# A change to a kernel

A Trainium2 kernel in raw Bass. Each change is traced through the code before it is run; then its result is given, and at the end why.

## The inputs

From the reference program:

~~~python
kernel_name = 'mk_xattn_seq_d2_seqx_r4_68b0c5'
~~~

The reference program's inputs, by name, type and shape:

~~~text
x: float32 [32, 128, 1024]
ctx_4096: float32 [32, 128, 1024]
L0_xattn_wq_rgb: float32 [128, 128]
L0_xattn_wk_rgb: float32 [128, 128]
L0_xattn_wv_rgb: float32 [128, 128]
L0_xattn_wq_point: float32 [128, 128]
L0_xattn_wk_point: float32 [128, 128]
L0_xattn_wv_point: float32 [128, 128]
L0_xattn_proj_r2p: float32 [128, 128]
L0_xattn_proj_p2r: float32 [128, 128]
L1_xattn_Wq: float32 [128, 128]
L1_xattn_bq: float32 [128]
L1_xattn_Wk: float32 [128, 128]
L1_xattn_bk: float32 [128]
L1_xattn_Wv: float32 [128, 128]
L1_xattn_bv: float32 [128]
L1_xattn_Wo: float32 [128, 128]
L1_xattn_bo: float32 [128]
L1_xattn_gn_w: float32 [128]
L1_xattn_gn_b: float32 [128]
~~~

## The kernel

This version passes the check below. Parts that the changes do not touch are left out, as marked.

~~~python
import concourse.bass as bass
from concourse import mybir
from concourse.alu_op_type import AluOpType as ALU
from contextlib import ExitStack
B, C, N, H = 32, 128, 1024, 8
EPS = 1e-5
PAIRS = B // 2
CH = N // C
HC = CH // 2
HALF = N // 2
QUADS = 4
H64 = C // 2
W32 = 32
TB = 4
PIECES = 4
# ... lines 16 to 19 left out
def cross_attention_pair_kernel(nc, x, y, weights, vectors, quad_rows, consts, out):
# ... lines 21 to 24 left out
    with ctx:
        def sb(name, shape, dt=f32):
            return ctx.enter_context(nc.sbuf_tensor(name, shape, dt))
        def pb(name, shape):
            return ctx.enter_context(nc.psum_tensor(name, shape, f32))
        def sem(name):
            return ctx.enter_context(nc.semaphore(name))
# ... lines 32 to 37 left out
        ident = cst[:, 0:C]
# ... lines 39 to 41 left out
        zero_eps = cst[:, k0:k0 + 4]
# ... lines 43 to 50 left out
        raw = [sb(f"raw{n}", [C, 2, N]) for n in range(4)]
        y_blocks = [sb(f"y_blocks{n}", [C, QUADS, N // QUADS]) for n in range(4)]
# ... lines 53 to 58 left out
        sk = sb("sk", [C, 2, C])
        smax = sb("smax", [C, 6])
        ssum = sb("ssum", [C, 6])
        sinv = sb("sinv", [C, 6])
# ... lines 63 to 69 stand in the diff
        cshift = [sb(f"cshift{n}", [C, 2]) for n in range(2)]
        pq_hi = [sb(f"pq_hi{n}", [C, 2, 2, C], f32r) for n in range(2)]
# ... lines 72 to 81 stand in the diff
        nscale = sb("nscale", [C, 2])
        nbias = sb("nbias", [C, 2])
        res = [sb(f"res{n}", [C, N]) for n in range(4)]
        tpx = [pb(f"tpx{n}", [C, HC, C]) for n in range(2)]
        gacc = pb("gacc", [C, HALF])
        mid = pb("mid", [C, 2, HALF])
        mid0, mid1 = mid[:, 0, :], mid[:, 1, :]
        stat = pb("stat", [C, HALF])
# ... lines 90 to 98 stand in the diff
        y_in = [sem(f"y_in{n}") for n in range(4)]
        blocks_in = [sem(f"blocks_in{n}") for n in range(4)]
        x_half_in = [sem(f"x_half_in{n}") for n in range(2)]
        y_half_in = [sem(f"y_half_in{n}") for n in range(2)]
        stored = [sem(f"stored{n}") for n in range(4)]
        prepared = sem("prepared")
        attn_zero = sem("attn_zero")
# ... lines 106 to 112 stand in the diff
        gram_ready = sem("gram_ready")
        u12_done = sem("u12_done")
        u3_done = sem("u3_done")
        u12_ready = sem("u12_ready")
# ... lines 117 to 139 left out
        split_hi = sem("split_hi")
        split_lo = sem("split_lo")
        o_done = sem("o_done")
        o_out = sem("o_out")
# ... lines 144 to 153 stand in the diff
        norm_ready = sem("norm_ready")
        normed = sem("normed")
        last_normed = sem("last_normed")
        def steps(eng, step):
# ... lines 158 to 164 left out
        BOTH = slice(0, 2)
        block = ctx.enter_context(nc.Block())
        @block.sync
        def _(sp):
            def load_x(h, n):
                sp.dma_start(raw[n][:, 0, :], x[4 * h + n]).then_inc(x_in[n], 16)
            def load_y(h, n):
                sp.dma_start(raw[n][:, 1, :], y[4 * h + n]).then_inc(y_in[n], 16)
            def load_blocks(h, n):
                blocks = y[4 * h + n].rearrange("(i c) (a m) -> i a c m", c=W32, a=QUADS)
                for i in range(QUADS):
                    sp.dma_start(y_blocks[n][:, i, :], blocks[i]).then_inc(blocks_in[n], 16)
            sp.dma_start(cst[:, :], consts).then_inc(consts_in, 16)
            for i in range(2):
                cols = slice(HALF * i, HALF * (i + 1))
                sp.dma_start(raw[0][:, 0, cols], x[0][:, cols]).then_inc(x_half_in[i], 16)
                sp.dma_start(raw[0][:, 1, cols], y[0][:, cols]).then_inc(y_half_in[i], 16)
            load_x(0, 1)
            load_y(0, 1)
            sp.dma_start(vec[:, :], vectors).then_inc(weights_in, 16)
            sp.dma_start(quad[:, :, :], quad_rows).then_inc(weights_in, 16)
            sp.dma_start(wt[:, :, :], weights).then_inc(weights_in, 16)
# ... lines 187 to 198 stand in the diff
                sp.wait_ge(split_lo, 2 * n + 2)
# ... lines 200 to 215 stand in the diff
                    if b == 1:
                        sp.wait_ge(last_normed, 2)
# ... lines 218 to 229 stand in the diff
                step(i, 0, True, True, True)
                step(i, 1, True, True, True)
            last = PAIRS // 2 - 1
            step(last, 0, True, True, True, refill=False)
            step(last, 1, True, True, True, refill=False)
            step(last + 1, 0, False, True, True)
            step(last + 1, 1, False, False, True)
            for n in range(4):
                sp.wait_ge(stored[n], 16 * (B // 4 + 1))
        @block.tensor
        def _(pe):
# ... lines 241 to 246 stand in the diff
            pe.wait_ge(ones_set, TB)
            def x_transpose(h, u, b, i):
                slot = 2 * u + b
                n = 2 * (4 * h + slot) + i
                if i == 0:
                    pe.wait_ge(x_in[slot], 16 * (h + 1))
                pe.wait_ge(xt_ready, n - 1)
                chunks = raw[slot][:, 0, :].rearrange("c (r m) -> c m r", m=CH)
# ... lines 255 to 281 stand in the diff
                if begin == 0 and end == CH:
                    pe.wait_ge(xt_ready, 2 * n + 2)
                    pe.wait_ge(yt_ready, 2 * n + 2)
                elif begin % HC == 0:
                    pe.wait_ge(xt_ready, 2 * n + begin // HC + 1)
                    pe.wait_ge(yt_ready, 2 * n + begin // HC + 1)
                if begin == 0 and not (isinstance(n, int) and n < 1):
                    pe.wait_ge(gram_ready, n)
                for c in range(begin, end):
                    mm = pe.matmul(gacc[:, 0:2 * C + 1], t[slot][:, c, C:2 * C], t[slot][:, c, :],
                                   start=(c == 0), stop=(c == CH - 1))
                if end == CH:
                    mm.then_inc(gram_done, 1)
            def out_half(h, u, b, half, last=False):
                bank = o_last[b][half] if last else oacc[half]
                slot = 2 * u + b
# ... lines 298 to 305 left out
                cols = slice(half * HALF, (half + 1) * HALF)
# ... lines 307 to 312 left out
                for s in range(2):
                    mm = pe.matmul(bank[:, :], pq_lo[u][:, b, s, :], xy_hi[slot][:, s, cols],
                                   start=False, stop=(s == 1))
                mm.then_inc(o_done, 1)
            def group_moments(p, bs=BOTH):
                pe.wait_ge(mom_ready, p + 1 + bs.start)
                pe.matmul(stat_mb[:, :, bs], mean_w, mom[:, :, bs], start=True, stop=True).then_inc(stat_done, 1)
            def u_products(p):
# ... lines 321 to 327 left out
                for a in range(2):
                    dst = mid0[:, a * 2 * C:(a + 1) * 2 * C]
                    mm = pe.matmul(dst, gram[:, a, 0:C], wt[:, 0:2, :], start=True, stop=True)
                mm.then_inc(u12_done, 1)
                for a in range(2):
                    mm = pe.matmul(mid1[:, a * C:(a + 1) * C], gram[:, a, C:2 * C], w("kT"), start=True, stop=True)
                mm.then_inc(u3_done, 1)
            def scores(p):
# ... lines 336 to 351 left out
                for j in range(4):
                    q = slice(W32 * j, W32 * (j + 1))
                    s3 = mid0[q, 4 * W32:6 * W32]
                    mm = pe.matmul(s3, w("bq_rows")[:, q], sk[:, :, q], start=False, stop=True)
                mm.then_inc(scores_done, 1)
            def z_operands(p):
                pe.wait_ge(attn_ready, p + 1)
            def z_products(p):
                for s in range(3):
                    for r in range(2):
                        i, a, name = ((0, s, "vp"), (1, s, "vr"))[r] if s < 2 else (2, r, "oT")
                        for g in range(2):
                            k = g ^ r
                            rows, cols = slice(H64 * g, H64 * (g + 1)), slice(H64 * k, H64 * (k + 1))
                            mm = pe.matmul(mid[cols, g, s * C:(s + 1) * C], attn[rows, 2 * i + a, :], w(name)[rows, :],
                                           start=True, stop=True, tile_position=(H64 * g, H64 * k))
                mm.then_inc(z_done, 1)
            def m_products(p, last):
# ... lines 370 to 372 left out
                pe.matmul(mid1[:, 0:2 * C], w("ppT"), z[:, 0, 0:2, :], start=True, stop=True)
                pe.matmul(mid1[:, 2 * C:4 * C], w_rot[:, 0, :], z[:, 1, 0:2, :], start=True, stop=True).then_inc(m12_done, 1)
                pe.matmul(mid0[:, 0:C], w("v"), z[:, 0, 2, :], start=True, stop=True)
                pe.matmul(mid0[:, C:2 * C], w_rot[:, 1, :], z[:, 1, 2, :], start=True, stop=True).then_inc(m3_done, 1)
                pe.wait_ge(abv_ready, p + 1)
                pe.matmul(mid0[:, 2 * C:2 * C + 2], w("oT"), abv[:, :], start=True, stop=True)\
                    .then_inc(wo_abv_done, 1)
            def pq_products(p):
                pe.wait_ge(n_ready, p + 1)
                for a in range(2):
                    for s in range(2):
                        k = 2 * a + s
                        mm = pe.matmul(mid1[:, k * C:(k + 1) * C], nmat[:, 1 - s, a, :], nmat[:, 2, a, :],
                                       start=True, stop=True)
                mm.then_inc(pq_done, 1)
# ... lines 388 to 445 stand in the diff
                    out_half(h - 1, u, 1, 1, True)
                    group_moments(p - 2, slice(1, 2))
            steps(pe, step)
        @block.scalar
        def _(act):
            def xt_out(h, u, b, i):
                slot = 2 * u + b
                n = 4 * h + slot
                act.wait_ge(x_transposed, 2 * n + i + 1)
                if i == 0 and not (isinstance(n, int) and n < TB):
                    act.wait_ge(gram_done, n - TB + 1)
                act.activation(t[slot][:, HC * i:HC * (i + 1), 0:C], tpx[i][:, :, :], ACT.Copy)\
                    .then_inc(xt_ready, 1)
            def keys_times_sums(p):
                if isinstance(p, int) and p < 1:
# ... lines 461 to 464 left out
                for a in range(2):
                    last = act.activation(sk[:, a, :], w("kT"), ACT.Copy, scale=gram[:, a, 2 * C:2 * C + 1])
                last.then_inc(sk_ready, 1)
            def norm_scale(p):
# ... lines 469 to 476 left out
            def u12_out(p):
                act.wait_ge(u12_done, p + 1)
                act.activation(u12[:, :, :, :], mid0[:, :], ACT.Copy).then_inc(u12_ready, 1)
            def exponent(p):
                act.wait_ge(shifted, p + 1)
                act.activation(probs[:, :, :], sc[:, :, :], ACT.Exp).then_inc(exp_ready, 1)
            def z_out_last(p):
                act.wait_ge(z_done, p + 1)
                bank = mid[:, 0, 0:3 * C].rearrange("p (s c) -> p s c", c=C)
                act.activation(z[0:H64, 0, :, :], bank[0:H64, :, :], ACT.Copy)
                act.activation(z[H64:C, 1, :, :], bank[H64:C, :, :], ACT.Copy).then_inc(z_ready, 1)
            def z_out(p):
                act.wait_ge(z_done, p + 1)
                act.activation(z[0:H64, :, :, :], mid[0:H64, :, 0:3 * C].rearrange("p r (s c) -> p r s c", c=C), ACT.Copy)
                act.activation(z[H64:C, :, :, :], mid[H64:C, ::-1, 0:3 * C].rearrange("p r (s c) -> p r s c", c=C),
                               ACT.Copy).then_inc(z_ready, 1)
            def pq_high(p, parity):
                act.wait_ge(pq_done, p + 1)
                act.activation(pq_hi[parity][:, :, :, :], mid1[:, :], ACT.Copy).then_inc(pqhi_ready, 1)
            def gram_out(p, b):
                n = 2 * p + b
                act.wait_ge(gram_done, n + 1)
                if b == 0 and not (isinstance(p, int) and p < 1):
                    act.wait_ge(u3_done, p)
                    act.wait_ge(u3_ready, p)
                    act.wait_ge(sk_ready, p)
                act.activation(gram[:, b, :], gacc[:, 0:2 * C + 1], ACT.Copy).then_inc(gram_ready, 1)
            def split_high(h, u, b, s, back):
                slot = 2 * u + b
# ... lines 506 to 513 left out
            def out_to_sbuf(h, u, b, half):
                n = 4 * h + 2 * u + b
                act.wait_ge(o_done, 2 * n + half + 1)
                if half == 0:
                    act.wait_ge(stored[2 * u + b], 16 * (h + 1))
                act.activation(res[2 * u + b][:, half * HALF:(half + 1) * HALF], oacc[half][:, :], ACT.Copy)\
                    .then_inc(o_out, 1)
            def normalise_last(h, u, b, halves):
                act.wait_ge(norm_ready, 2 * h + u + 2 + b)
                act.wait_ge(stored[2 * u + b], 16 * (h + 1))
                for half in halves:
                    last = act.activation(res[2 * u + b][:, half * HALF:(half + 1) * HALF], o_last[b][half][:, :],
                                          ACT.Identity, bias=nbias[:, b:b + 1], scale=nscale[:, b:b + 1])
                last.then_inc(normed, 1)
            def normalise(h, u, b):
# ... lines 529 to 534 stand in the diff
                    xt_out(h, u, 0, 0)
                    xt_out(h, u, 0, 1)
                    split_high(h, u, 0, 0, back)
                    xt_out(h, u, 1, 0)
                    split_high(h, u, 0, 1, back)
# ... lines 540 to 602 stand in the diff
        @block.vector
        def _(dve):
            dve.memset(warm[:, :], 0.0).then_inc(warm_set, 1)
            dve.memset(attn[:, :, :], 0.0).then_inc(attn_zero, 1)
# ... lines 607 to 609 left out
            dve.memset(gate[:, 2:3], 0.0).then_inc(normed, 2)
            dve.memset(gate[:, 8:9], 0.0).then_inc(x_in[0], 16)
            dve.memset(gate[:, 9:10], 0.0).then_inc(y_in[0], 16)
            dve.memset(gate[:, 7:8], 0.0).then_inc(norm_ready, 1)
            for n in range(4):
                dve.memset(gate[:, 3 + n:4 + n], 0.0).then_inc(stored[n], 16)
            dve.wait_ge(attn_zero, 1)
            def prepare():
# ... lines 618 to 620 left out
                dve.tensor_scalar(w("qpT"), w("qpT"), s0, None, ALU.mult).then_inc(prepared, 1)
                dve.tensor_scalar(w("qrT"), w("qrT"), s0, None, ALU.mult).then_inc(prepared, 1)
                dve.tensor_scalar(w("qT"), w("qT"), s1, None, ALU.mult).then_inc(prepared, 1)
                dve.tensor_scalar(w("bq_rows"), w("bq_rows"), s1, None, ALU.mult).then_inc(prepared, 1)
                dve.tensor_scalar(nbq[:, :], col("bq"), s1 * N, None, ALU.mult).then_inc(prepared, 1)
                dve.tensor_copy(mask6[:, 0:4, :], other_head.unsqueeze(1).broadcast_to([C, 4, W32]))
                dve.wait_ge(prepared, 5)
                for a in range(2):
                    last = dve.scalar_tensor_tensor(out=mask6[:, 4 + a, :], in0=bk32, scalar=nbq[:, :],
# ... lines 630 to 644 stand in the diff
                dst = t[slot][:, HC * i:HC * (i + 1), C:2 * C].rearrange("p m (i c) -> p m i c", c=W32)
                dve.transpose(dst, blocks[:, HC * i:HC * (i + 1)]).then_inc(yt_ready, 1)
            def pq_low(p, parity):
                dve.wait_ge(pqhi_ready, p + 1)
                dve.tensor_tensor(pq_lo[parity][:, :, :, :].rearrange("p a s c -> p (a s c)"), mid1[:, :],
                                  pq_hi[parity][:, :, :, :].rearrange("p a s c -> p (a s c)").bitcast(f32),
                                  ALU.subtract).then_inc(pqlo_ready, 1)
            def half_stats(h, u, b, half):
                n = 4 * h + 2 * u + b
                dve.wait_ge(o_out, 2 * n + half + 3)
                dve.bn_stats(hstat[:, b, half, :], res[2 * u + b][:, half * HALF:(half + 1) * HALF])\
                    .then_inc(hstat_ready, 1)
# ... lines 657 to 659 left out
            def half_moments(p, bs=BOTH):
                dve.wait_ge(hstat_ready, 4 * p + 2 * bs.stop)
                dve.memset(gate[:, 0:1], 0.0)
                for b in range(bs.start, bs.stop):
                    dve.bn_aggr(pstat[:, b, :], hstat[:, b, :, :]).then_inc(pstat_ready, 1)
            def partition_moments(p, u, bs=BOTH):
# ... lines 666 to 694 stand in the diff
                    dve.wait_ge(normed, 2 * p + 1)
                    dve.wait_ge(last_normed, 1)
                dve.tensor_scalar(nscale[:, b:b + 1], rstd[:, b:b + 1], col("gn_w"), None, ALU.mult)\
                    .then_inc(nscale_ready, 1)
                dve.wait_ge(nscale_ready, p + 1 + b)
                dve.scalar_tensor_tensor(out=nbias[:, b:b + 1], in0=cmu[:, b:b + 1], scalar=nscale[:, b:b + 1],
                                         in1=col("gn_b"), op0=ALU.mult, op1=ALU.add).then_inc(norm_ready, 1)
            def z_out_last(p):
                dve.wait_ge(z_done, p + 1)
                bank = mid[:, 1, 0:3 * C].rearrange("p (s c) -> p s c", c=C)
                dve.tensor_copy(z[0:H64, 1, :, :], bank[0:H64, :, :])
                dve.tensor_copy(z[H64:C, 0, :, :], bank[H64:C, :, :]).then_inc(z_bank1_ready, 1)
            def normalise_last(h, u, b, half):
                dve.wait_ge(norm_ready, 2 * h + u + 2 + b)
                dve.wait_ge(stored[2 * u + b], 16 * (h + 1))
                dve.tensor_scalar(res[2 * u + b][:, half * HALF:(half + 1) * HALF], o_last[b][half][:, :],
                                  nscale[:, b:b + 1], nbias[:, b:b + 1], ALU.mult, ALU.add).then_inc(last_normed, 1)
            def normalise(h, u, b):
                dve.wait_ge(norm_ready, 2 * h + u + 2)
                dve.tensor_scalar(res[2 * u + b][:, :], res[2 * u + b][:, :], nscale[:, b:b + 1], nbias[:, b:b + 1],
                                  ALU.mult, ALU.add).then_inc(last_normed, 1)
            def u3_out(p):
                dve.wait_ge(u3_done, p + 1)
                for a in range(2):
                    last = dve.scalar_tensor_tensor(out=u3[:, a, :], in0=w("bk_rows"),
                                                    scalar=gram[:, a, 2 * C:2 * C + 1],
                                                    in1=mid1[:, a * C:(a + 1) * C], op0=ALU.mult, op1=ALU.add)
                last.then_inc(u3_ready, 1)
            def shift_scores(p):
                dve.wait_ge(scores_done, p + 1)
                dve.tensor_tensor(sc[:, :, :], sc[:, :, :], mask6[:, :, :], ALU.add).then_inc(masked, 1)
                dve.wait_ge(masked, p + 1)
                dve.tensor_reduce(smax[:, :], sc[:, :, :], AX.X, ALU.max).then_inc(max_ready, 1)
                dve.wait_ge(max_ready, p + 1)
                dve.tensor_tensor(sc[:, :, :], sc[:, :, :], smax[:, :].unsqueeze(2).broadcast_to([C, 6, W32]),
                                  ALU.subtract).then_inc(shifted, 1)
            def softmax_out(p):
# ... lines 732 to 742 left out
                for j in range(QUADS):
                    q = slice(W32 * j, W32 * (j + 1))
                    half = slice(W32 * (j % 2), W32 * (j % 2 + 1))
                    last = dve.tensor_tensor(attn[q, :, half], probs[q, :, :],
# ... lines 747 to 750 left out
            def n12_out(p):
                dve.wait_ge(m12_done, p + 1)
                dve.tensor_tensor(nmat[:, 0:2, :, :].rearrange("p i a c -> p (i a) c"),
                                  mid1[:, :].rearrange("p (i c) -> p i c", c=C),
                                  ident.unsqueeze(1).broadcast_to([C, 4, C]), ALU.add)
            def n3_out(p):
                dve.wait_ge(m3_done, p + 1)
                dve.wait_ge(wo_abv_done, p + 1)
                dve.tensor_tensor(nmat[:, 2, :, :], mid0[:, 0:2 * C].rearrange("p (i c) -> p i c", c=C),
                                  ident.unsqueeze(1).broadcast_to([C, 2, C]), ALU.add).then_inc(n_ready, 1)
            def c_out(p, parity):
                dve.wait_ge(wo_abv_done, p + 1)
                dve.tensor_scalar(cshift[parity][:, :], mid0[:, 2 * C:2 * C + 2], col("bo"), None, ALU.add)\
                    .then_inc(c_ready, 1)
            def step(h, u, front, middle, back):
                p = 2 * h + u
# ... lines 767 to 829 stand in the diff
        @block.gpsimd
        def _(pool):
            pool.wait_ge(consts_in, 16)
            def split_low(h, u, b, s):
                slot = 2 * u + b
                pool.wait_ge(split_hi, 2 * (4 * h + slot) + s + 1)
                for c in range(PIECES):
                    cols = slice(c * N // PIECES, (c + 1) * N // PIECES)
                    piece = pool.tensor_tensor(xy_lo[slot][:, s, cols], raw[slot][:, s, cols],
                                               xy_hi[slot][:, s, cols].bitcast(f32), ALU.subtract)
                piece.then_inc(split_lo, 1)
            def deviation(p, bs=BOTH):
                pool.wait_ge(var_ready, p + 1 + bs.start)
                pool.tensor_tensor(rstd[:, bs], var[:, bs], neg_half[:, bs], ALU.pow).then_inc(rstd_ready, 1)
# ... lines 844 to 889 left out
~~~

## The check

Each version is built for the chip and then run in the instruction-level simulator with its race detector on. The run must end, and the outputs must be finite and agree with the reference within bounds. A version can fail by a data race, a semaphore race, a deadlock, NaN or inf, wrong values, a read of memory that it has not written, or a refusal by the build. The simulator fills memory that was never written with NaN and refuses most reads of bytes that still belong to an earlier tile.

## Change 1, to the kernel above

~~~diff
--- before.py
+++ after.py
@@ -63,7 +63,6 @@
         attn = sb("attn", [C, 6, H64])
         warm = sb("warm", [C, 4 * C])
         abv_m = sb("abv_m", [C, 2, W32])
-        abv_s = sb("abv_s", [C, 2])
         abv = sb("abv", [C, 2])
         z = sb("z", [C, 2, 3, C])
         nmat = sb("nmat", [C, 3, 2, C])
@@ -72,10 +71,7 @@
         pq_lo = [sb(f"pq_lo{n}", [C, 2, 2, C], f32r) for n in range(2)]
         gate = sb("gate", [1, 10])
         hstat = sb("hstat", [C, 2, 2, 6])
-        pstat = sb("pstat", [C, 2, 2])
         mom = sb("mom", [C, 2, 2])
-        gmom = sb("gmom", [C, 2, 2])
-        neg_var = sb("neg_var", [C, 2])
         var = sb("var", [C, 2])
         rstd = sb("rstd", [C, 2])
         cmu = sb("cmu", [C, 2])
@@ -90,9 +86,12 @@
         sc = mid0[:, 0:6 * W32].rearrange("p (i c) -> p i c", c=W32)
         probs = mid0[:, 6 * W32:12 * W32].rearrange("p (i c) -> p i c", c=W32)
         stat_mb = stat[:, 0:4].rearrange("p (m b) -> p m b", b=2)
+        pstat = stat[:, 8:12].rearrange("p (b m) -> p b m", m=2)
+        mean_s, square_s, abv_s = stat[:, 16:18], stat[:, 24:26], stat[:, 32:34]
+        gsquare, gvar = stat[:, 40:42], stat[:, 48:50]
         oacc = [pb(f"oacc{n}", [C, HALF]) for n in range(2)]
         o_last = [oacc, [gacc, mid1]]
-        y_first = [oacc, [mid0, mid1]]
+        y_early = [oacc, [mid0, mid1], oacc, oacc]
         consts_in = sem("consts_in")
         weights_in = sem("weights_in")
         x_in = [sem(f"x_in{n}") for n in range(4)]
@@ -106,7 +105,7 @@
         warm_set = sem("warm_set")
         ones_set = sem("ones_set")
         x_transposed = sem("x_transposed")
-        y_first_done = sem("y_first_done")
+        y_early_done = sem("y_early_done")
         xt_ready = sem("xt_ready")
         yt_ready = sem("yt_ready")
         gram_done = sem("gram_done")
@@ -144,10 +143,11 @@
         hstat_ready = sem("hstat_ready")
         pstat_ready = sem("pstat_ready")
         mean_ready = sem("mean_ready")
+        square_ready = sem("square_ready")
         mom_ready = sem("mom_ready")
         stat_done = sem("stat_done")
-        gmom_ready = sem("gmom_ready")
-        neg_var_ready = sem("neg_var_ready")
+        gsquare_ready = sem("gsquare_ready")
+        gvar_ready = sem("gvar_ready")
         var_ready = sem("var_ready")
         rstd_ready = sem("rstd_ready")
         nscale_ready = sem("nscale_ready")
@@ -187,12 +187,11 @@
             k = WNAMES.index("prT")
             sp.dma_start(w_rot[0:H64, :, :], weights[H64:C, k:k + 2, :]).then_inc(weights_in, 16)
             sp.dma_start(w_rot[H64:C, :, :], weights[0:H64, k:k + 2, :]).then_inc(weights_in, 16)
-            load_x(0, 2)
-            load_blocks(0, 2)
-            load_x(0, 3)
-            load_blocks(0, 3)
-            load_y(0, 2)
-            load_y(0, 3)
+            for n in range(2, 4):
+                load_x(0, n)
+                load_y(0, n)
+            for n in range(2):
+                load_blocks(1, n)
             def refill_slot(h, u, b, first):
                 n = 4 * h + 2 * u + b
                 sp.wait_ge(split_hi, 2 * n + 2)
@@ -200,16 +199,17 @@
                 sp.wait_ge(x_transposed, 2 * n + 2)
                 load_x(h + 1, 2 * u + b)
                 if first:
-                    sp.wait_ge(y_first_done, 2 * b + 2)
+                    sp.wait_ge(y_early_done, 2 * n + 2)
+                    load_y(h + 1, 2 * u + b)
+                    if u == 1:
+                        load_blocks(h + 1, 2 * u + b)
                 else:
                     sp.wait_ge(yt_ready, 2 * n + 2)
-                load_blocks(h + 1, 2 * u + b)
-                load_y(h + 1, 2 * u + b)
-            def store(h, u, b, front, middle):
+                    load_blocks(h + 1, 2 * u + b)
+                    load_y(h + 1, 2 * u + b)
+            def store(h, u, b, middle):
                 q = 4 * h + 2 * u + b - 4
-                if front:
-                    sp.wait_ge(normed, q + 3)
-                elif middle:
+                if middle:
                     sp.wait_ge((normed, last_normed)[b], (q + 3, 1)[b])
                 else:
                     sp.wait_ge(normed, q + 2)
@@ -218,12 +218,11 @@
                 sp.dma_start(out[q], res[2 * u + b][:, :]).then_inc(stored[2 * u + b], 16)
             def step(h, u, front, middle, back, refill=True):
                 if front and refill:
-                    refill_slot(h, u, 0, not middle)
-                if back:
-                    store(h, u, 0, front, middle)
-                    store(h, u, 1, front, middle)
-                if front and refill:
-                    refill_slot(h, u, 1, not middle)
+                    for b in range(2):
+                        refill_slot(h, u, b, isinstance(h, int) and h == 0)
+                if back and not front:
+                    store(h, u, 0, middle)
+                    store(h, u, 1, middle)
             step(0, 0, True, False, False)
             step(0, 1, True, True, False)
             with sp.Fori(1, PAIRS // 2 - 1) as i:
@@ -241,6 +240,9 @@
             def warm_up():
                 for k in range(WARM):
                     pe.matmul(oacc[0][:, 0:3 * C], warm[:, 0:C], warm[:, C:4 * C], start=True, stop=True)
+            def keep_warm(count):
+                for k in range(count):
+                    pe.matmul(tpx[0][:, 0, :], warm[:, 0:C], warm[:, C:2 * C], start=True, stop=True)
             pe.wait_ge(warm_set, 1)
             warm_up()
             pe.wait_ge(consts_in, 16)
@@ -255,27 +257,29 @@
                 for c in range(HC):
                     mm = pe.transpose(tpx[i][:, c, :], chunks[:, HC * i + c], ident)
                 mm.then_inc(x_transposed, 1)
-            def x_transpose_first(b, i):
-                if b == 0:
+            def x_transpose_early(n, i):
+                if n == 0:
                     pe.wait_ge(x_half_in[i], 16)
-                else:
-                    if i == 0:
-                        pe.wait_ge(x_in[1], 16)
-                    pe.wait_ge(xt_ready, i + 1)
+                elif i == 0:
+                    pe.wait_ge(x_in[n], 16)
+                if n > 0:
+                    pe.wait_ge(xt_ready, 2 * n - 1 + i)
                 for c in range(HC):
                     cols = slice((HC * i + c) * C, (HC * i + c + 1) * C)
-                    mm = pe.transpose(tpx[i][:, c, :], raw[b][:, 0, cols], ident)
+                    mm = pe.transpose(tpx[i][:, c, :], raw[n][:, 0, cols], ident)
                 mm.then_inc(x_transposed, 1)
-            def y_transpose_first(b, i):
-                if b == 0:
+            def y_transpose_early(n, i):
+                if n == 0:
                     pe.wait_ge(y_half_in[i], 16)
                 elif i == 0:
-                    pe.wait_ge(y_in[1], 16)
-                bank = y_first[b][i][:, :].rearrange("p (c r) -> p c r", r=C)
+                    pe.wait_ge(y_in[n], 16)
+                if n > 1:
+                    pe.wait_ge(yt_ready, (1, 5)[n - 2] + i)
+                bank = y_early[n][i][:, :].rearrange("p (c r) -> p c r", r=C)
                 for c in range(HC):
                     cols = slice((HC * i + c) * C, (HC * i + c + 1) * C)
-                    mm = pe.transpose(bank[:, c, :], raw[b][:, 1, cols], ident)
-                mm.then_inc(y_first_done, 1)
+                    mm = pe.transpose(bank[:, c, :], raw[n][:, 1, cols], ident)
+                mm.then_inc(y_early_done, 1)
             def gram_chunks(h, u, b, begin, end):
                 slot = 2 * u + b
                 n = 4 * h + slot
@@ -388,58 +392,75 @@
             def step(h, u, front, middle, back):
                 p = 2 * h + u
                 if front and not middle:
-                    x_transpose_first(0, 0)
-                    y_transpose_first(0, 0)
-                    x_transpose_first(0, 1)
-                    y_transpose_first(0, 1)
+                    x_transpose_early(0, 0)
+                    y_transpose_early(0, 0)
+                    x_transpose_early(0, 1)
+                    y_transpose_early(0, 1)
                     gram_chunks(h, u, 0, 0, 4)
-                    x_transpose_first(1, 0)
-                    y_transpose_first(1, 0)
+                    x_transpose_early(1, 0)
+                    y_transpose_early(1, 0)
                     gram_chunks(h, u, 0, 4, 8)
-                    x_transpose_first(1, 1)
-                    y_transpose_first(1, 1)
+                    x_transpose_early(1, 1)
+                    y_transpose_early(1, 1)
                     gram_chunks(h, u, 1, 0, 8)
-                if front and middle:
+                elif front and not back:
+                    x_transpose_early(2, 0)
+                    x_transpose_early(2, 1)
+                    y_transpose_early(2, 0)
+                    y_transpose_early(2, 1)
+                    u_products(p - 1)
+                    gram_chunks(h, u, 0, 0, 4)
+                    scores(p - 1)
+                    gram_chunks(h, u, 0, 4, 8)
+                    x_transpose_early(3, 0)
+                    x_transpose_early(3, 1)
+                    y_transpose_early(3, 0)
+                    y_transpose_early(3, 1)
+                    z_operands(p - 1)
+                    z_products(p - 1)
+                    gram_chunks(h, u, 1, 0, 4)
+                    m_products(p - 1, False)
+                    gram_chunks(h, u, 1, 4, 6)
+                    pq_products(p - 1)
+                    gram_chunks(h, u, 1, 6, 8)
+                elif front:
                     x_transpose(h, u, 0, 0)
                     x_transpose(h, u, 0, 1)
-                if middle:
                     u_products(p - 1)
-                if back and (front or middle):
                     out_half(h - 1, u, 0, 0)
-                if back and front:
                     out_half(h - 1, u, 0, 1)
-                if middle:
                     scores(p - 1)
-                if back and middle and not front:
+                    out_half(h - 1, u, 1, 0)
+                    out_half(h - 1, u, 1, 1)
+                    x_transpose(h, u, 1, 0)
+                    gram_chunks(h, u, 0, 0, 3)
+                    z_operands(p - 1)
+                    gram_chunks(h, u, 0, 3, 4)
+                    z_products(p - 1)
+                    gram_chunks(h, u, 0, 4, 8)
+                    x_transpose(h, u, 1, 1)
+                    group_moments(p - 2)
+                    m_products(p - 1, False)
+                    gram_chunks(h, u, 1, 0, 4)
+                    pq_products(p - 1)
+                    gram_chunks(h, u, 1, 4, 8)
+                elif middle:
+                    u_products(p - 1)
+                    out_half(h - 1, u, 0, 0)
+                    scores(p - 1)
                     out_half(h - 1, u, 0, 1)
                     out_half(h - 1, u, 1, 0)
                     out_half(h - 1, u, 1, 1)
                     z_operands(p - 1)
-                if back and front:
-                    out_half(h - 1, u, 1, 0)
-                    out_half(h - 1, u, 1, 1)
-                if front and middle:
-                    x_transpose(h, u, 1, 0)
-                    gram_chunks(h, u, 0, 0, 3)
-                    z_operands(p - 1)
-                    gram_chunks(h, u, 0, 3, 4)
-                if middle:
                     z_products(p - 1)
-                if front and middle:
-                    gram_chunks(h, u, 0, 4, 8)
-                    x_transpose(h, u, 1, 1)
-                if middle:
-                    m_products(p - 1, not front)
-                if back and (front or middle):
-                    group_moments(p - 2)
-                if front and middle:
-                    gram_chunks(h, u, 1, 0, 4)
-                if middle:
+                    keep_warm(4)
+                    m_products(p - 1, True)
+                    keep_warm(2)
                     pq_products(p - 1)
-                if front and middle:
-                    gram_chunks(h, u, 1, 4, 8)
-                if back and not front and not middle:
+                    keep_warm(2)
+                else:
                     out_half(h - 1, u, 0, 0, True)
+                    group_moments(p - 3)
                     out_half(h - 1, u, 0, 1, True)
                     out_half(h - 1, u, 1, 0, True)
                     group_moments(p - 2, slice(0, 1))
@@ -529,6 +550,10 @@
                 act.wait_ge(norm_ready, 2 * h + u + 2)
                 act.activation(res[2 * u + b][:, :], res[2 * u + b][:, :], ACT.Identity,
                                bias=nbias[:, b:b + 1], scale=nscale[:, b:b + 1]).then_inc(normed, 1)
+            def store(h, u, b):
+                q = 4 * h + 2 * u + b - 4
+                act.wait_ge(normed, q + 3)
+                act.dma_start(out[q], res[2 * u + b][:, :]).then_inc(stored[2 * u + b], 16)
             def step(h, u, front, middle, back):
                 p = 2 * h + u
                 if front and not middle:
@@ -540,63 +565,62 @@
                     gram_out(p, 0)
                     xt_out(h, u, 1, 1)
                     split_high(h, u, 1, 0, back)
+                    split_high(h, u, 1, 1, back)
                     gram_out(p, 1)
                     keys_times_sums(p)
-                if middle:
+                elif front and not back:
+                    xt_out(h, u, 0, 0)
+                    xt_out(h, u, 0, 1)
                     u12_out(p - 1)
-                if front and middle:
+                    split_high(h, u, 0, 0, back)
+                    exponent(p - 1)
+                    gram_out(p, 0)
+                    xt_out(h, u, 1, 0)
+                    xt_out(h, u, 1, 1)
+                    z_out(p - 1)
+                    split_high(h, u, 0, 1, back)
+                    split_high(h, u, 1, 0, back)
+                    pq_high(p - 1, 1 - u)
+                    gram_out(p, 1)
+                    keys_times_sums(p)
+                    split_high(h, u, 1, 1, back)
+                elif front:
+                    u12_out(p - 1)
                     xt_out(h, u, 0, 0)
-                if back and (front or middle):
                     out_to_sbuf(h - 1, u, 0, 0)
-                if front and middle:
                     xt_out(h, u, 0, 1)
-                if front and middle and not back:
-                    split_high(h, 0, 1, 1, False)
-                if back and front:
                     out_to_sbuf(h - 1, u, 0, 1)
                     split_high(h, u, 0, 0, back)
-                if middle:
                     exponent(p - 1)
-                if back and middle and not front:
-                    out_to_sbuf(h - 1, u, 0, 1)
-                if back and middle:
                     out_to_sbuf(h - 1, u, 1, 0)
-                if back and front:
                     split_high(h, u, 0, 1, back)
-                if back and middle:
                     out_to_sbuf(h - 1, u, 1, 1)
-                if front and middle:
                     xt_out(h, u, 1, 0)
-                if back and front:
                     split_high(h, u, 1, 0, back)
-                if front and middle:
                     z_out(p - 1)
-                if middle and not front:
-                    z_out_last(p - 1)
-                if front and middle:
                     gram_out(p, 0)
                     xt_out(h, u, 1, 1)
-                if front and middle and not back:
-                    split_high(h, u, 0, 0, back)
-                if back and front:
                     split_high(h, u, 1, 1, back)
-                if middle:
-                    pq_high(p - 1, 1 - u)
-                if back and (front or middle):
                     norm_scale(p - 2)
                     normalise(h - 1, u, 0)
-                if front and middle and not back:
-                    split_high(h, u, 0, 1, back)
-                if front and middle:
+                    pq_high(p - 1, 1 - u)
+                    store(h, u, 0)
                     gram_out(p, 1)
-                if back and front:
                     normalise(h - 1, u, 1)
-                if front and middle:
                     keys_times_sums(p)
-                if front and middle and not back:
-                    split_high(h, u, 1, 0, back)
-                    split_high(h, u, 1, 1, back)
-                if back and not front and not middle:
+                    store(h, u, 1)
+                elif middle:
+                    u12_out(p - 1)
+                    out_to_sbuf(h - 1, u, 0, 0)
+                    exponent(p - 1)
+                    out_to_sbuf(h - 1, u, 0, 1)
+                    out_to_sbuf(h - 1, u, 1, 0)
+                    out_to_sbuf(h - 1, u, 1, 1)
+                    z_out_last(p - 1)
+                    pq_high(p - 1, 1 - u)
+                    norm_scale(p - 2)
+                    normalise(h - 1, u, 0)
+                else:
                     normalise_last(h - 1, u, 0, range(2))
                     normalise_last(h - 1, u, 1, range(1))
             steps(act, step)
@@ -630,15 +654,15 @@
                                                     in1=other_head, op0=ALU.mult, op1=ALU.add)
                 last.then_inc(prepared, 1)
                 dve.wait_ge(prepared, 6)
-            def y_first_out(b, i):
-                dve.wait_ge(y_first_done, 2 * b + i + 1)
-                dve.tensor_copy(t[b][:, HC * i:HC * (i + 1), C:2 * C],
-                                y_first[b][i][:, :].rearrange("p (c r) -> p c r", r=C)).then_inc(yt_ready, 1)
+            def y_early_out(n, i):
+                dve.wait_ge(y_early_done, 2 * n + i + 1)
+                dve.tensor_copy(t[n][:, HC * i:HC * (i + 1), C:2 * C],
+                                y_early[n][i][:, :].rearrange("p (c r) -> p c r", r=C)).then_inc(yt_ready, 1)
             def y_transpose(h, u, b, i):
                 slot = 2 * u + b
                 n = 4 * h + slot
                 if i == 0:
-                    dve.wait_ge(blocks_in[slot], 16 * QUADS * (h if u == 0 else h + 1))
+                    dve.wait_ge(blocks_in[slot], 16 * QUADS * h)
                     if not (isinstance(n, int) and n < TB):
                         dve.wait_ge(gram_done, n - TB + 1)
                 blocks = y_blocks[slot][:, :, :].rearrange("p i (c m) -> p m i c", c=W32)
@@ -666,29 +690,23 @@
                 count = p + 1 + bs.start
                 dve.wait_ge(pstat_ready, 2 * p + bs.stop)
                 dve.wait_ge(c_ready, p + 1)
-                dve.tensor_tensor(mom[:, 0, bs], pstat[:, bs, 0], cshift[u][:, bs], ALU.add).then_inc(mean_ready, 1)
+                dve.tensor_tensor(mean_s[:, bs], pstat[:, bs, 0], cshift[u][:, bs], ALU.add).then_inc(mean_ready, 1)
+                dve.tensor_tensor(mom[:, 0, bs], pstat[:, bs, 0], cshift[u][:, bs], ALU.add)
                 dve.wait_ge(mean_ready, count)
-                for b in range(bs.start, bs.stop):
-                    mean = mom[:, 0, b:b + 1]
-                    last = dve.scalar_tensor_tensor(out=mom[:, 1, b:b + 1], in0=mean, scalar=mean, in1=pstat[:, b, 1:2],
-                                                    op0=ALU.mult, op1=ALU.add)
-                last.then_inc(mom_ready, 1)
-            def moments_out(p, bs=BOTH):
-                dve.wait_ge(stat_done, p + 1 + bs.start)
-                dve.tensor_tensor(gmom[:, :, bs], stat_mb[:, :, bs], zero_eps.rearrange("p (m b) -> p m b", b=2)[:, :, bs],
-                                  ALU.add).then_inc(gmom_ready, 1)
-            def neg_variance(p, u, bs=BOTH):
-                dve.wait_ge(gmom_ready, p + 1 + bs.start)
-                for b in range(bs.start, bs.stop):
-                    mean = gmom[:, 0, b:b + 1]
-                    last = dve.scalar_tensor_tensor(out=neg_var[:, b:b + 1], in0=mean, scalar=mean,
-                                                    in1=gmom[:, 1, b:b + 1], op0=ALU.mult, op1=ALU.subtract)
-                last.then_inc(neg_var_ready, 1)
-                dve.wait_ge(norm_ready, p + 1 + bs.start)
-                dve.tensor_tensor(cmu[:, bs], cshift[u][:, bs], gmom[:, 0, bs], ALU.subtract)
-            def variance(p, bs=BOTH):
-                dve.wait_ge(neg_var_ready, p + 1 + bs.start)
-                dve.tensor_scalar(var[:, bs], neg_var[:, bs], -1.0, EPS, ALU.mult, ALU.max).then_inc(var_ready, 1)
+                dve.tensor_tensor(square_s[:, bs], mean_s[:, bs], mean_s[:, bs], ALU.mult).then_inc(square_ready, 1)
+                dve.wait_ge(square_ready, count)
+                dve.tensor_tensor(mom[:, 1, bs], square_s[:, bs], pstat[:, bs, 1], ALU.add).then_inc(mom_ready, 1)
+            def variance(p, u, bs=BOTH):
+                count = p + 1 + bs.start
+                dve.wait_ge(stat_done, count)
+                dve.tensor_tensor(gsquare[:, bs], stat_mb[:, 0, bs], stat_mb[:, 0, bs], ALU.mult).then_inc(gsquare_ready, 1)
+                dve.wait_ge(gsquare_ready, count)
+                dve.scalar_tensor_tensor(out=gvar[:, bs], in0=stat_mb[:, 1, bs], scalar=EPS, in1=gsquare[:, bs],
+                                         op0=ALU.add, op1=ALU.subtract).then_inc(gvar_ready, 1)
+                dve.wait_ge(gvar_ready, count)
+                dve.wait_ge(norm_ready, count)
+                dve.tensor_scalar(var[:, bs], gvar[:, bs], EPS, None, ALU.max).then_inc(var_ready, 1)
+                dve.tensor_tensor(cmu[:, bs], cshift[u][:, bs], stat_mb[:, 0, bs], ALU.subtract)
             def norm_scale_last(p, b):
                 dve.wait_ge(rstd_ready, p + 1 + b)
                 if b == 0:
@@ -767,63 +785,68 @@
                 if front and not middle:
                     for b in range(2):
                         for i in range(2):
-                            y_first_out(b, i)
+                            y_early_out(b, i)
                     prepare()
-                if front and middle:
+                elif front and not back:
+                    y_early_out(2, 0)
+                    y_early_out(2, 1)
+                    u3_out(p - 1)
+                    shift_scores(p - 1)
+                    softmax_out(p - 1)
+                    y_early_out(3, 0)
+                    y_early_out(3, 1)
+                    n12_out(p - 1)
+                    n3_out(p - 1)
+                    c_out(p - 1, 1 - u)
+                    pq_low(p - 1, 1 - u)
+                elif front:
                     y_transpose(h, u, 0, 0)
-                if middle:
                     u3_out(p - 1)
-                if front and middle:
                     y_transpose(h, u, 0, 1)
-                if back and (front or middle):
                     half_stats(h - 1, u, 0, 0)
-                if middle:
                     shift_scores(p - 1)
-                if back and front:
                     half_stats(h - 1, u, 0, 1)
-                if middle:
                     softmax_out(p - 1)
-                if front and middle:
                     y_transpose(h, u, 1, 0)
-                if back and middle and not front:
-                    half_stats(h - 1, u, 0, 1)
-                if back and (front or middle):
                     half_stats(h - 1, u, 1, 0)
                     half_stats(h - 1, u, 1, 1)
                     half_moments(p - 2)
                     partition_moments(p - 2, u)
-                if front and middle:
                     y_transpose(h, u, 1, 1)
-                if middle and not front:
-                    z_out_last(p - 1)
-                if middle:
+                    variance(p - 2, u)
                     n12_out(p - 1)
                     n3_out(p - 1)
                     c_out(p - 1, 1 - u)
-                if back and (front or middle):
-                    moments_out(p - 2)
-                    neg_variance(p - 2, u)
-                    variance(p - 2)
-                if middle:
                     pq_low(p - 1, 1 - u)
-                if middle and not front:
-                    normalise(h - 1, u, 1)
-                if back and not front and not middle:
+                elif middle:
+                    u3_out(p - 1)
+                    half_stats(h - 1, u, 0, 0)
+                    shift_scores(p - 1)
+                    softmax_out(p - 1)
+                    half_stats(h - 1, u, 0, 1)
+                    z_out_last(p - 1)
+                    half_stats(h - 1, u, 1, 0)
+                    n12_out(p - 1)
+                    n3_out(p - 1)
+                    c_out(p - 1, 1 - u)
+                    half_stats(h - 1, u, 1, 1)
+                    pq_low(p - 1, 1 - u)
+                    half_moments(p - 2)
+                    partition_moments(p - 2, u)
+                    variance(p - 2, u)
+                else:
                     half_stats_last(h - 1, u, 0, 0)
                     half_stats_last(h - 1, u, 0, 1)
                     half_moments(p - 2, slice(0, 1))
                     partition_moments(p - 2, u, slice(0, 1))
+                    normalise(h - 1, 0, 1)
                     half_stats_last(h - 1, u, 1, 0)
-                    moments_out(p - 2, slice(0, 1))
-                    neg_variance(p - 2, u, slice(0, 1))
-                    variance(p - 2, slice(0, 1))
+                    variance(p - 2, u, slice(0, 1))
                     norm_scale_last(p - 2, 0)
                     half_stats_last(h - 1, u, 1, 1)
                     half_moments(p - 2, slice(1, 2))
                     partition_moments(p - 2, u, slice(1, 2))
-                    moments_out(p - 2, slice(1, 2))
-                    neg_variance(p - 2, u, slice(1, 2))
-                    variance(p - 2, slice(1, 2))
+                    variance(p - 2, u, slice(1, 2))
                     norm_scale_last(p - 2, 1)
                     normalise_last(h - 1, u, 1, 1)
             steps(dve, step)
~~~

### Trace

1. Hunks in order.
   - `abv_s`, `pstat`, `gmom` and `neg_var` leave SBUF. `pstat`, `mean_s`, `square_s`, `abv_s`, `gsquare` and `gvar` become columns of PSUM bank `stat`.
   - `y_first` becomes `y_early`, four slots over `oacc`, `mid0`, `mid1`.
   - Semaphores: `y_early_done`, `square_ready`, `gsquare_ready`, `gvar_ready`.
   - Sync: new initial loads, `refill_slot` and `store`; loop stores go to the ScalarE queue.
   - TensorE: `keep_warm` on `tpx[0]`, early transposes for slots 2 and 3, reordered `step`, `group_moments(p - 3)`.
   - ScalarE: `store`, reordered `step`.
   - VectorE: `y_early_out`, blocks count `16 * QUADS * h`, a new moments and variance chain, reordered `step`.

2. Does bank reuse for early transposes hold? For `y_early`, n=2 waits `yt_ready` 1+i, which is the copy of n=0 half i out of `oacc[i]`. For n=3 it waits 5+i, the copy of n=2 half i. For x, n waits 2n-1+i: the earlier user of `tpx[i]` has index 2(n-1)+i, so its count is 2n-1+i. `mid0` and `mid1` hold n=1; slot 1's whole-range gram waits `yt_ready` 4 before `u_products(0)`. Ordered.

3. Do the loads match the counts? Slots 0 and 1 get `load_blocks(1, n)` at the start: 64, and `y_transpose` at h=1 waits 64*1. The refill at h=1 gives 128 for h=2. Slots 2 and 3 get 64 from refill(0,1). For h=0, `y_early_done` must reach 2n+2, that is 2, 4, 6, 8 for n=0..3, and each slot makes two increments. At h=7 only u=0 and u=1 with refill=False run. Counts agree.

4. Can ScalarE `store` read early? `normed` starts at 2; pair p-2, image b, is done at 2+q+1 = q+3, the value waited for. The next writer of `res` waits `stored`, 16 from the gate plus 16 per store. Closed by `act.wait_ge(normed, q + 3)`.

5. Can the tail deadlock? At h=8, u=0, p=16, VectorE runs `pq_low(15)` and then `partition_moments(14)` and `variance(14)`, waiting `stat_done` 15. TensorE's `group_moments(14)` is now in step (8,1), after `out_half(7,1,0,0,True)`. That product's low operand comes from `pq_low(15)`, issued before the wait, and `oacc[0]` is freed by ScalarE's `out_to_sbuf` calls, which precede `norm_scale(14)`. No cycle shows in the printed lines. `normalise(7, 0, 1)` waits `norm_ready` 16: one gate plus pairs 0..14 is 16. `norm_scale_last(15, 0)` waits `normed` 31: 2+28+1. These agree.

6. Loop order, p middle: TensorE's `group_moments(p-2)` stands before `m_products`; VectorE's `variance` stands before `n12_out`; ScalarE's `norm_scale` stands before `pq_high`. The moments need outputs that ScalarE writes before `z_out`, so the chain runs forward. In step (0,1), `y_early_out(3, i)` stands after `softmax_out(0)`, while TensorE issues `scores` before `y_transpose_early(3, 0)`; this also runs forward.

7. Does `keep_warm` overwrite a live bank? It writes `tpx[0]` in step (8,0). The last reader, `xt_out(7,1,1,0)`, gave `xt_ready` 63, and `gram_chunks(7,1,1,...)` waited for 63 and then 64 on TensorE. `warm_set` covers the operand. Clear.

8. Bank `stat` now has VectorE writes and TensorE writes. The Trainium skill's PSUM page makes simultaneous accesses of two engines to one bank and quadrant a collision. After `mom_ready`, VectorE in the loop runs only `y_transpose(h,u,1,1)` (SBUF) before `dve.wait_ge(stat_done, count)`. In the tail it runs `normalise` (on `res`) and `half_stats_last(1,0)`, whose body is left out. The next `pstat` write follows that wait. The uses of `abv_s` are left out; nothing is concluded from them.

9. Are the new operands legal? Four operations take two tensor inputs from PSUM: `mean_s * mean_s`, `square_s + pstat`, `stat_mb * stat_mb`, and `in0=stat_mb[:, 1, bs]` with `in1=gsquare[:, bs]`. The skill's PSUM page says VectorE may take at most one such tensor, and that a second reads as zeros with no error. Under that, `mom[:, 1]` becomes 0 and `var` becomes EPS, which gives finite wrong values. The old code copied `stat_mb` to SBUF first. Whether the build or the simulator enforces the rule is not shown. On the chip's stated behaviour, the fault is one of values, met at the final comparison.

10. The remaining write is `cmu`. The old `neg_variance` wrote `cmu` and then `variance` wrote `var` with `var_ready`, so VectorE's ordered completion put `cmu` behind that count. The new lines are `dve.tensor_scalar(var[:, bs], ...).then_inc(var_ready, 1)` followed by `dve.tensor_tensor(cmu[:, bs], cshift[u][:, bs], stat_mb[:, 0, bs], ALU.subtract)`, with no increment.

11. Who reads `cmu`? In the tail, VectorE's `norm_scale_last` reads it after `nscale_ready`, raised by a VectorE instruction later than `cmu`: ordered. In the loop, `norm_ready` comes from ScalarE's `norm_scale`, whose body is left out. `normalise` needs the same `nbias`, which the printed counterpart builds from `cmu`. Its input chain is `var_ready`, `deviation` on GpSimd, then `rstd_ready`.

12. Does another count order ScalarE behind `cmu`? For p=4 in the loop, `variance(2)` raises `var_ready` 3 and then issues `cmu`. The next printed VectorE increments are `n_ready`, `c_ready` and `pqlo_ready`. ScalarE's `norm_scale(2)` stands before `pq_high(3)`, the first ScalarE wait reached through `n_ready`. At p=16, `pq_high(15)` comes first, but its chain through `n_ready` 16 precedes `variance(14)` on VectorE. So no printed edge puts `cmu` before the read. The intended write-after-read edge, `dve.wait_ge(norm_ready, count)`, protects only the previous pair's values.

13. Is `mom` safe? `mom[:, 0]` has no increment, but the later `mom[:, 1]` raises `mom_ready` on the same FIFO engine. `var` is overwritten only after `norm_ready`, which follows the GpSimd read.

14. Ranking. The loop's `cmu` write comes after its only published count, while ScalarE's scale step consumes it through `rstd_ready`; an ordering-based detector meets this in the first loop iteration, on any schedule, provided the unseen body reads `cmu` as its VectorE counterpart does. The two-PSUM-input operations rank second, as wrong values later or as a refusal if the build checks them. The forecast is a data race on `cmu` between VectorE and ScalarE.

Verdict before the run: it fails with a data race (chance of passing: 30 in 100).

### Result

The version was refused by the build.

~~~text
AssertionError: tensor_tensor: in0 and in1 cannot both be in PSUM; an instruction reads at most one non-scalar input from PSUM (copy one to SBUF first)
  line 852, in _: steps(dve, step)
  line 161, in steps: step(i, 0, True, True, True)
  line 814, in step: partition_moments(p - 2, u)
  line 696, in partition_moments: dve.tensor_tensor(square_s[:, bs], mean_s[:, bs], mean_s[:, bs], ALU.mult).then_inc(square_ready, 1)
~~~

## Trying a fix

Step 9 named this fault. The message stops at its first case, `mean_s[:, bs]` given twice at line 696, called from line 814, both in columns of `stat`. Three further operations, on `square_s`, `stat_mb` and `gsquare`, need one SBUF input too. The publication order of steps 10 to 12 is also mended.

~~~diff
--- before.py
+++ after.py
@@ -73,4 +73,7 @@
         hstat = sb("hstat", [C, 2, 2, 6])
         mom = sb("mom", [C, 2, 2])
+        square_s = sb("square_s", [C, 2])
+        gmean = sb("gmean", [C, 2])
+        gsquare = sb("gsquare", [C, 2])
         var = sb("var", [C, 2])
         rstd = sb("rstd", [C, 2])
@@ -88,6 +91,6 @@
         stat_mb = stat[:, 0:4].rearrange("p (m b) -> p m b", b=2)
         pstat = stat[:, 8:12].rearrange("p (b m) -> p b m", m=2)
-        mean_s, square_s, abv_s = stat[:, 16:18], stat[:, 24:26], stat[:, 32:34]
-        gsquare, gvar = stat[:, 40:42], stat[:, 48:50]
+        mean_s, abv_s = stat[:, 16:18], stat[:, 32:34]
+        gvar = stat[:, 48:50]
         oacc = [pb(f"oacc{n}", [C, HALF]) for n in range(2)]
         o_last = [oacc, [gacc, mid1]]
@@ -147,4 +150,5 @@
         mom_ready = sem("mom_ready")
         stat_done = sem("stat_done")
+        gmean_ready = sem("gmean_ready")
         gsquare_ready = sem("gsquare_ready")
         gvar_ready = sem("gvar_ready")
@@ -691,8 +695,8 @@
                 dve.wait_ge(pstat_ready, 2 * p + bs.stop)
                 dve.wait_ge(c_ready, p + 1)
-                dve.tensor_tensor(mean_s[:, bs], pstat[:, bs, 0], cshift[u][:, bs], ALU.add).then_inc(mean_ready, 1)
-                dve.tensor_tensor(mom[:, 0, bs], pstat[:, bs, 0], cshift[u][:, bs], ALU.add)
+                dve.tensor_tensor(mean_s[:, bs], pstat[:, bs, 0], cshift[u][:, bs], ALU.add)
+                dve.tensor_tensor(mom[:, 0, bs], pstat[:, bs, 0], cshift[u][:, bs], ALU.add).then_inc(mean_ready, 1)
                 dve.wait_ge(mean_ready, count)
-                dve.tensor_tensor(square_s[:, bs], mean_s[:, bs], mean_s[:, bs], ALU.mult).then_inc(square_ready, 1)
+                dve.tensor_tensor(square_s[:, bs], mean_s[:, bs], mom[:, 0, bs], ALU.mult).then_inc(square_ready, 1)
                 dve.wait_ge(square_ready, count)
                 dve.tensor_tensor(mom[:, 1, bs], square_s[:, bs], pstat[:, bs, 1], ALU.add).then_inc(mom_ready, 1)
@@ -700,5 +704,7 @@
                 count = p + 1 + bs.start
                 dve.wait_ge(stat_done, count)
-                dve.tensor_tensor(gsquare[:, bs], stat_mb[:, 0, bs], stat_mb[:, 0, bs], ALU.mult).then_inc(gsquare_ready, 1)
+                dve.tensor_copy(gmean[:, bs], stat_mb[:, 0, bs]).then_inc(gmean_ready, 1)
+                dve.wait_ge(gmean_ready, count)
+                dve.tensor_tensor(gsquare[:, bs], stat_mb[:, 0, bs], gmean[:, bs], ALU.mult).then_inc(gsquare_ready, 1)
                 dve.wait_ge(gsquare_ready, count)
                 dve.scalar_tensor_tensor(out=gvar[:, bs], in0=stat_mb[:, 1, bs], scalar=EPS, in1=gsquare[:, bs],
@@ -706,6 +712,6 @@
                 dve.wait_ge(gvar_ready, count)
                 dve.wait_ge(norm_ready, count)
+                dve.tensor_tensor(cmu[:, bs], cshift[u][:, bs], stat_mb[:, 0, bs], ALU.subtract)
                 dve.tensor_scalar(var[:, bs], gvar[:, bs], EPS, None, ALU.max).then_inc(var_ready, 1)
-                dve.tensor_tensor(cmu[:, bs], cshift[u][:, bs], stat_mb[:, 0, bs], ALU.subtract)
             def norm_scale_last(p, b):
                 dve.wait_ge(rstd_ready, p + 1 + b)
~~~

Each of the four operations now takes one tensor from PSUM and one from SBUF. `mean_ready` moves to the later write and covers both; `gmean_ready` rises once per call, so its count equals `count`. `cmu` now precedes `var_ready`. Three two-column tiles replace four small ones removed by the change, so space should hold. The left-out uses of `abv_s` and the wider reordering, never yet simulated, remain the main risk. Chance of passing: 73 in 100.

The patched version passed the check.

The run confirms that the build accepts all four mended operations and that the order of the whole kernel holds in the simulator; the patched version was not run on a chip. For the check, the patch cures the fault. It gives up the PSUM places of `square_s` and `gsquare` and adds one copy with a wait. No run tested the move of `cmu` alone, so that hunk is not proven necessary.

## Why change 1 failed

The deciding rule, on the Trainium skill's PSUM page and enforced by the build, is that a VectorE instruction reads at most one non-scalar tensor from PSUM. Before the change, SBUF operands kept it: `mom` and `pstat` in the moments, and for the variance `gmom`, written to SBUF from `stat_mb` plus `zero_eps`.

On a chip. The build refuses this version, so no program exists and nothing reaches a chip.

The trace in hindsight. Step 9 listed all four operations and the rule, but said "Whether the build or the simulator enforces the rule is not shown" and placed the fault "at the final comparison". Here the build met it first. Step 14 then ranked these operations below the `cmu` race. The check lists a refusal by the build among its failures, each version is built before it is run, and `pb` fixes the operands' memory while the program is built. That comes before any race can be observed, so step 14's ranking was the error.

The `cmu` concern of steps 10 to 12 was not run, and rests on ScalarE's `norm_scale`, whose body is left out. The patched version does not have it: `cmu` is now written before the `var` write whose `then_inc(var_ready, 1)` starts the chain to `rstd_ready`.

To carry over. When a change moves small VectorE temporaries from SBUF into a PSUM bank, count the PSUM tensor inputs, pointer scalars aside, of every VectorE instruction that reads them. Two in one instruction is a build refusal here, and ranks ahead of any race.
